# A change to a kernel

A Trainium2 kernel in raw Bass. Each change is traced through the code before it is run; then its result is given, and at the end why.

## The inputs

From the reference program:

~~~python
kernel_name = 'mk_vit_tower_d1_tok_img768_r4_5db87c'
~~~

The reference program's inputs, by name, type and shape:

~~~text
x: float32 [4, 3, 112, 112]
L0_tok_w: float32 [192, 3, 8, 8]
L0_tok_b: float32 [192]
L0_attn_qkv_w: float32 [576, 192]
L0_attn_qkv_b: float32 [576]
L0_attn_out_w: float32 [192, 192]
L0_attn_out_b: float32 [192]
L0_ffn_Wr: float32 [16, 192]
L0_ffn_W1: float32 [16, 192, 768]
L0_ffn_b1: float32 [16, 768]
L0_ffn_W2: float32 [16, 768, 192]
L0_ffn_b2: float32 [16, 192]
~~~

## The kernel

This version passes the check below. Parts that the changes do not touch are left out, as marked.

~~~python
from contextlib import ExitStack
import concourse.bass as bass
from concourse import mybir
F32 = mybir.dt.float32
BF16 = mybir.dt.bfloat16
U32 = mybir.dt.uint32
I32 = mybir.dt.int32
ALU = mybir.AluOpType
ACT = mybir.ActivationFunctionType
AX = mybir.AxisListType.X
P = 128
IMG = 4
TP = 98
NQ = 2 * TP
NT = 2 * IMG
TOK = NT * TP
D = 192
KC = 96
H, HD = 12, 16
PARTS = 3
STACK = (((0, 1, 2), (3, 4), (5,)), ((0, 3, 5), (1, 4), (2,)))
TILES = 3
XW, YW = 2 * NQ, NQ
LOW = 32
NE, FF = 16, 768
FC = FF // P
CAP = P
NOV = 12
ROW = D + 2
RING = 8
EOG = 4
LAST = NE - 1
W2R = FC * D + FC
XS_LOADS = ((0, 1), (1, 4), (4, 10), (10, 16))
AWAKE = {("A1", 0): 2, ("A3", 1): 4, ("S2", 1): 6,
         ("D1", 3): 4, ("D2", 3): 4, ("D3", 3): 14, ("E1", 3): 3, ("E2", 3): 10}
AWAKE_TOKENS = 6
AWAKE_COUNTS = 30
WARM_SCALES = 2
GROUP = 4
PROBS = 2 * GROUP
MAGIC = 12582912.0
BIG = 65536.0
LARGE = 1e30
EPS = 1e-5
BANKS = (5, 6, 7)
FILL_HEAD, FILL_TAIL = 4, 0
C_ID, C_MAGIC, C_EXPERT, C_E128, C_THR, C_TRI16, C_OVC, C_I12, C_LT = 0, 128, 140, 156, 172, 178, 434, 450, 462
C_PICK = C_LT + TP
C_N = C_PICK + H
# ... lines 51 to 69 left out
        done = 0
# ... lines 71 to 76 left out
    last, late = IMG - 1, IMG - 2
# ... lines 78 to 80 left out
def vit_block(nc, xp, wtok, tokb, wqkv, wout, wr, w1, w2, b2, consts, out):
    order = schedule()
    piece, free_from, users = {}, {bank: 0 for bank in BANKS}, {bank: 0 for bank in BANKS}
    for at, (kind, b, _) in enumerate(order):
# ... lines 85 to 92 left out
    with ExitStack() as ctx:
        def sb(name, shape, dt=F32):
            return ctx.enter_context(nc.sbuf_tensor(name, shape, dt))
        def sem(name):
            return ctx.enter_context(nc.semaphore(name))
        ps = ctx.enter_context(nc.psum_tensor("ps", [P, 8, 512], F32))
        halves_out = nc.dram_tensor("halves_out", (2 * TOK + (EOG + 1) * CAP, D), F32, kind="Internal").ap()
        slots = nc.dram_tensor("slots", ((NE + NOV) * CAP, ROW), F32, kind="Internal").ap()
        parts_out = nc.dram_tensor("parts_out", (IMG, PARTS, 2 * D, NQ), BF16, kind="Internal").ap()
# ... lines 102 to 128 left out
        parts = sb("parts", [P, PARTS, TILES * NQ], BF16)
        room = sb("room", [P, 3 * H * NQ])
# ... lines 131 to 143 left out
        rows = [sb(f"rows{k}", [TP, NT, ROW]) for k in range(2)]
# ... lines 145 to 147 left out
        second, lsum, second_exp = (sb(n, [TP, 2]) for n in ("second", "lsum", "second_exp"))
# ... lines 149 to 155 left out
        big = sb("big", [TP, 2, NE])
        sel = sb("sel", [TP, 2, 2, NE])
        slotf = sb("slotf", [TP, IMG, 2, 2])
        slotu = sb("slotu", [TP, IMG, 2, 2], U32)
        tokid = sb("tokid", [TP, 2, NT], U32)
        padrow = sb("padrow", [P, EOG + 1, ROW])
        ring1 = sb("ring1", [KC, RING, 2 * FF])
        ring2 = sb("ring2", [P, RING, W2R])
        ringb = sb("ringb", [P, RING, D])
        taken = [0]
        def view(width):
            taken[0] += width
            return room[:, taken[0] - width:taken[0]]
        xs = view(NE * ROW).rearrange("p (e c) -> p e c", e=NE)
        xsT = view(4 * CAP)[0:KC, :].rearrange("p (b k n) -> p b k n", b=2, k=2)
        hT = view(FC * CAP).rearrange("p (m n) -> p m n", m=FC)
        eo = view(2 * D).rearrange("p (b d) -> p b d", b=2)
        eog = view((EOG + 1) * D).rearrange("p (b d) -> p b d", b=EOG + 1)
        token_no = token_room[:, :]
        one_hot, last_id = pick_room[:, 0:TOK], pick_room[:, TOK:TOK + 2]
        split_in = [x_sb[:, 0:NT * D].rearrange("p (t d) -> p t d", t=NT), h]
        extra_cmp = view(NE * NE)[0:TP, :]
# ... lines 178 to 184 left out
        ident = con[:, C_ID:C_ID + P]
        con_in, x_in, wt_in, small_in, row_in, pad_in = (sem(n) for n in
            ("con_in", "x_in", "wt_in", "small_in", "row_in", "pad_in"))
        ring_in = [sem(f"ring_in{i}") for i in range(RING)]
# ... lines 189 to 199 left out
        part_stored = [sem(f"part_stored{p}") for p in range(PARTS)]
# ... lines 201 to 208 left out
        t_done, xsT_ready, w1_done, gelu_done, w2_done, eo_ready, eog_ready = (sem(n) for n in
            ("t_done", "xsT_ready", "w1_done", "gelu_done", "w2_done", "eo_ready", "eog_ready"))
        added = [sem(f"added{i}") for i in range(EOG)]
        numbered, ids_known, chosen = sem("numbered"), sem("ids_known"), sem("chosen")
        halves_in = [sem(f"halves_in{c}") for c in range(IMG)]
        last_sum, picked, summed, out_ready, out_done = (sem(n) for n in
            ("last_sum", "picked", "summed", "out_ready", "out_done"))
        acc_ready, counted, counts_read, extra_known, extra_scattered = (sem(n) for n in
            ("acc_ready", "counted", "counts_read", "extra_known", "extra_scattered"))
        extra_seen, extras_out = sem("extra_seen"), sem("extras_out")
        second_known, second_ready, gates_ready = sem("second_known"), sem("second_ready"), sem("gates_ready")
        extra_in, extra_turned, extra_x, extra_w1, extra_gelu, extra_w2, extra_sum, extra_out, extra_added = (
            sem(n) for n in ("extra_in", "extra_turned", "extra_x", "extra_w1", "extra_gelu", "extra_w2",
                             "extra_sum", "extra_out", "extra_added"))
        def load_of(e):
            return next(i for i, (first, end) in enumerate(XS_LOADS) if first <= e < end)
        block = ctx.enter_context(nc.Block())
        def bank_of(kind, b, i=0):
            return piece[kind, b, i][0]
        def bank_is_free(pe, kind, b, i=0):
            bank, turn, _ = piece[kind, b, i]
            if turn:
                pe.wait_ge(bank_read[bank], turn)
        def prob(n):
            return probs[n // GROUP % 2][:, n % GROUP]
        def computed(eng, kind, b, i=0):
            eng.wait_ge(misc_ready, piece[kind, b, i][2] + 1)
        def read_out(eng, kind, b, i=0):
            bank, turn, _ = piece[kind, b, i]
            eng.wait_ge(bank_read[bank], turn + 1)
        def freed_by(kind, b, i=0):
            return bank_read[piece[kind, b, i][0]]
        def side(e):
            return (e + e // LAST) % 2
        def extra_tiles(eng):
            eng.wait_ge(extra_known, 1)
            return eng.value_load(extra_id[0:1, NOV:NOV + 1], min_val=0, max_val=NOV)
        def later_tiles(eng, n, tile):
            with eng.If(n > 1):
                with eng.Fori(1, NOV) as i:
                    with eng.If(i < n):
                        tile(i)
        @block.sync
        def _(sp):
# ... lines 253 to 257 left out
            def load_first(e):
                r = e % RING
                sp.dma_start(ring1[:, r, :], w1[e]).then_inc(ring_in[r], 16)
            def load_second(e):
                r = e % RING
                sp.dma_start(ring2[:, r, :], w2[e]).then_inc(ring_in[r], 16)
                sp.dma_start(ringb[:, r, :], b2[e:e + 1, :].to_broadcast([P, D])).then_inc(ring_in[r], 16)
            def store_parts(b):
                for p in range(PARTS):
                    sp.wait_ge(part_ready, 2 * PARTS * b + 2 * p + 2)
                    sp.dma_start(parts_out[b, p].rearrange("(t p) n -> p t n", p=P),
                                 parts[:, p, :].rearrange("p (t n) -> p t n", t=TILES)).then_inc(part_stored[p], 16)
            def load_stacks(b):
                for p in range(PARTS):
                    sp.wait_ge(part_stored[p], 16 * (b + 1))
                    for i, stack in ((0, qst), (1, kst)):
                        for row in STACK[i][p]:
                            sp.dma_start(stack[HD * row:HD * (row + 1), b % 3, :, :],
                                         parts_out[b, p, D * i:D * (i + 1), :].rearrange("(f h) n -> f h n", h=H)
                                         ).then_inc(stack_in, 16)
# ... lines 278 to 300 left out
            for e in range(RING, NE):
                sp.wait_ge(eo_ready, e - RING + 1)
                load_first(e)
                load_second(e)
            def load_extra(i):
                e = sp.value_load(extra_id[0:1, bass.ds(i, 1)], min_val=0, max_val=NE - 1)
                sp.dma_start(ring1[:, 0, :], w1[bass.ds(e, 1), :, :].rearrange("e p f -> (e p) f")
                             ).then_inc(extra_in, 16)
                sp.dma_start(ring2[:, 0, :], w2[bass.ds(e, 1), :, :].rearrange("e p f -> (e p) f")
                             ).then_inc(extra_in, 16)
                sp.dma_start(ringb[:, 0, :], b2[bass.ds(e, 1), :].to_broadcast([P, D])).then_inc(extra_in, 16)
                sp.dma_start(xs[:, 0, :], slots[bass.ds(i * CAP + NE * CAP, CAP), :]).then_inc(extra_in, 16)
            n = extra_tiles(sp)
            with sp.If(n > 0):
                sp.wait_ge(eo_ready, RING + 1)
                sp.wait_ge(added[0], 16)
                sp.wait_ge(extra_scattered, 16 * 2 * NT)
                load_extra(0)
            def extra_tile(i):
                sp.wait_ge(extra_added, 16 * i)
                load_extra(i)
# ... lines 322 to 337 left out
        def image(ap, b):
            return ap.rearrange("p (k n) -> p k n", k=2)[:, :, NQ * b:NQ * (b + 1)]
# ... lines 340 to 358 left out
            def root(tiles, count):
                pool.wait_ge(var_ready, count)
                some = slice(tiles[0], tiles[-1] + 1)
                nc.gpsimd.tensor_tensor(rstd[:, some], var[:, some], power[:, some], ALU.pow).then_inc(rstd_ready, 1)
            pool_links = [2]
            def link(ins):
                pool_links[0] += 1
                ins.then_inc(pool_link, 1)
                pool.wait_ge(pool_link, pool_links[0])
# ... lines 368 to 407 left out
            def extra_tile(i):
                pool.wait_ge(extra_out, i + 1)
                pool.sem_inc(extra_seen, 1)
                nc.gpsimd.indirect_dma_start(
                    halves_out, bass.IndirectOffsetOnAxis(xs[:, 0, ROW - 1:ROW].bitcast(U32), axis=0),
                    eog[:, EOG, :], None).then_inc(extra_added, 16)
                pool.wait_ge(extra_added, 16 * i + 16)
# ... lines 415 to 418 left out
        def bring_group(act, group):
            act.wait_ge(pv_done, group + 1)
            b = group // 3
            if b >= 2:
                computed(act, "D1", b - 2, 1)
            nc.scalar.copy(oT[:, b % 2, group % 3, :],
                           ps[:, 4, 0:NQ]).then_inc(oT_ready, 1)
        @block.scalar
        def _(act):
# ... lines 428 to 432 left out
            for i in range(EOG):
                act.dma_start(slots[0:NE * CAP, :].rearrange("(t i p) c -> i p t c", i=EOG, p=CAP)[i],
                              padrow[:, i, :].unsqueeze(1).to_broadcast([P, NE // EOG, ROW])).then_inc(pad_in, 16)
            act.dma_start(slots[NE * CAP:(NE + NOV) * CAP, :].rearrange("(t p) c -> p t c", p=CAP),
                          padrow[:, EOG, :].unsqueeze(1).to_broadcast([P, NOV, ROW])).then_inc(pad_in, 16)
            act.wait_ge(con_in, 16)
            nc.scalar.copy(ltb[:, :], con[0:TP, C_LT:C_LT + TP]).then_inc(ltb_ready, 1)
            nc.scalar.activation(minus[:, :], ident, ACT.Copy, scale=-1.0).then_inc(minus_ready, 1)
            nc.scalar.copy(pick, con[:, C_PICK:C_PICK + H].unsqueeze(2).to_broadcast([P, H, TP])).then_inc(pick_ready, 1)
            for b in range(IMG):
# ... lines 443 to 445 left out
            def take_parts(b, p):
                for i, (at, width) in enumerate(((0, XW), (XW, YW))):
                    if p == 0:
                        computed(act, "A2", b, i)
                        if b:
                            for q in range(PARTS):
                                act.wait_ge(part_stored[q], 16 * b)
                    else:
                        act.wait_ge(rest_ready, 2 * (PARTS - 1) * b + 2 * (p - 1) + i + 1)
                    nc.scalar.copy(parts[:, p, at:at + width],
                                   ps[:, bank_of("A2", b, i), 0:width]).then_inc(part_ready, 1)
                    if p == PARTS - 1:
                        act.wait_ge(part_ready, 2 * PARTS * b + 2 * p + i + 1)
                        act.sem_inc(freed_by("A2", b, i), 1)
            for kind, b, s in order:
# ... lines 461 to 501 left out
                    read_out(act, "E2", b)
                    nc.scalar.activation(lexp[:, :, :], lg[:, :, :], ACT.Exp).then_inc(lexp_ready, 1)
                if kind == "G":
                    act.wait_ge(second_known, b + 1)
                    nc.scalar.activation(second_exp[:, :], second[:, :], ACT.Exp).then_inc(second_ready, 1)
            nc.scalar.activation(warm[:, 1:2], padrow[:, 0, 0:1], ACT.Gelu)
            def extra_tile(i):
                for m in range(FC):
                    act.wait_ge(extra_w1, FC * i + m + 1)
                    nc.scalar.activation(hT[:, m, :], ps[:, m % 4, 0:CAP], ACT.Gelu,
                                         bias=ring2[:, 0, FC * D + m:FC * D + m + 1]).then_inc(extra_gelu, 1)
                act.wait_ge(extra_w2, i + 1)
                nc.scalar.copy(warm[0:1, 1:2], con[0:1, 0:1])
            for e in range(NE):
                if e == RING:
                    n = extra_tiles(act)
                if e == LAST:
                    with act.If(n > 0):
                        act.wait_ge(w2_done, LAST)
                        extra_tile(0)
                    later_tiles(act, n, extra_tile)
                act.wait_ge(ring_in[e % RING], 48 * (e // RING + 1))
                for m in range(FC):
                    act.wait_ge(w1_done, FC * e + m + 1)
                    if m == 0 and e:
                        act.wait_ge(w2_done, e)
                    nc.scalar.activation(hT[:, m, :],
                                         ps[:, (FC * e + m) % 4, 0:CAP],
                                         ACT.Gelu, bias=ring2[:, e % RING, FC * D + m:FC * D + m + 1]
                                         ).then_inc(gelu_done, 1)
        @block.vector
        def _(dve):
            links = [0]
            def link(ins):
                links[0] += 1
                ins.then_inc(dve_link, 1)
                dve.wait_ge(dve_link, links[0])
            V = nc.vector
# ... lines 540 to 544 left out
            V.tensor_reduce(amax[:, 1:2], wt_sb[:, :], AX, ALU.max,
                            apply_absolute_value=True).then_inc(amax_ready, 1)
            dve.wait_ge(x_in, 16)
            V.tensor_reduce(amax[:, 0:1], x_sb[0:KC, :], AX, ALU.max,
                            apply_absolute_value=True).then_inc(amax_ready, 1)
            dve.wait_ge(amax_turned, 1)
            link(V.tensor_reduce(qs[:, 0:1], ps[0:2, 5, 0:KC], AX, ALU.max))
            link(V.tensor_scalar(qs[:, 1:2], qs[:, 0:1], 1e-8, 1.0 / 127.0, ALU.max, ALU.mult))
            V.tensor_scalar(qs[:, 2:4], con[0:2, C_ID:C_ID + 2], qs[:, 1:2], None, ALU.mult).then_inc(scale_diag, 1)
            dve.wait_ge(scale_spread, 1)
            link(V.tensor_copy(sc[:, 0:2], ps[:, 5, 256:258]))
# ... lines 556 to 558 left out
            halves = wt_sb[:, :].rearrange("p (k n) -> p k n", k=2)
            V.tensor_scalar(halves, halves, sc[0:KC, 4:5], 127.0, ALU.mult, ALU.min).then_inc(dve_link, 1)
            links[0] += 1
            for b in range(IMG):
# ... lines 563 to 565 left out
                if b == 0:
                    dve.wait_ge(dve_link, links[0] - 1)
                    link(V.tensor_scalar(halves, halves, -127.0, MAGIC, ALU.max, ALU.add))
                    V.tensor_scalar(wtq[:, :, :], halves, MAGIC, None, ALU.subtract).then_inc(weights_quantised, 1)
                else:
                    dve.wait_ge(dve_link, links[0])
                V.tensor_scalar(image(x_sb[0:KC, :], b), image(x_sb[0:KC, :], b), -127.0, MAGIC,
                                ALU.max, ALU.add).then_inc(clipped, 1)
            def embed(b):
                dve.wait_ge(tok_done, b + 1)
                V.scalar_tensor_tensor(h[:, 2 * b:2 * b + 2, :],
                                       ps[0:TP, b, 0:2 * D].rearrange("p (t d) -> p t d", t=2), sc[0:TP, 2:3],
                                       rowb[:, :].unsqueeze(1).to_broadcast([TP, 2, D]),
                                       ALU.mult, ALU.add).then_inc(h_ready, 1)
            def moments(tiles):
                for t in tiles:
                    last = V.bn_stats(stats[:, t, :], h[:, t, :])
                link(last)
                for t in tiles:
                    last = V.bn_aggr(mv[:, t, :], stats[:, t, :])
                link(last)
                some = slice(tiles[0], tiles[-1] + 1)
                V.tensor_scalar(var[:, some], mv[:, some, 1], EPS, None, ALU.add).then_inc(var_ready, 1)
            def normalise(tiles, dst, done):
                for t in tiles:
                    V.tensor_scalar(dst[:, t, 0:D], h[:, t, :], mv[:, t, 0:1], rstd[:, t:t + 1],
                                    ALU.subtract, ALU.mult).then_inc(done, 1)
            def over_experts(ap):
                return ap.unsqueeze(2).to_broadcast([TP, 2, NE])
            def constant(c):
                return con[0:TP, c:c + NE].unsqueeze(1).to_broadcast([TP, 2, NE])
            def choose(b):
# ... lines 598 to 613 left out
                V.tensor_tensor(lg[:, :, :], logits, over_experts(best[:, :, 0]),
                                ALU.subtract).then_inc(freed_by("E2", b), 1)
                V.tensor_tensor(second[:, :], best[:, :, 1], best[:, :, 0], ALU.subtract).then_inc(second_known, 1)
                dve.wait_ge(lexp_ready, b + 1)
                link(V.tensor_reduce(lsum[:, :], lexp[:, :, :], AX, ALU.add))
# ... lines 619 to 622 left out
            def place(b):
                t2 = slice(2 * b, 2 * b + 2)
                ranks = ps[0:TP, bank_of("E3", b), 0:2 * NE].rearrange("p (t e) -> p t e", t=2)
                link(V.tensor_scalar(big[:, :, :], ranks, float(CAP), BIG, ALU.is_ge, ALU.mult))
                V.tensor_tensor(rkv[:, t2, :], ranks, constant(C_E128), ALU.add).then_inc(freed_by("E3", b), 1)
                read_out(dve, "E3", b)
                link(V.tensor_tensor(big[:, :, :], big[:, :, :], rkv[:, t2, :], ALU.add))
                for k in range(2):
                    last = V.tensor_tensor(sel[:, k, :, :], oh[:, k, t2, :], big[:, :, :], ALU.mult)
                link(last)
                link(V.tensor_reduce(slotf[:, b, :, :], sel[:, :, :, :], AX, ALU.add))
                V.tensor_copy(slotu[:, b, :, :], slotf[:, b, :, :]).then_inc(slot_ready, 1)
            def first_norm(b):
                dve.wait_ge(rstd_ready, b + 1)
                normalise(range(2 * b, 2 * b + 2), xn1, xn1_ready)
# ... lines 638 to 645 left out
            for kind, b, i in order:
# ... lines 647 to 654 left out
                if kind == "N":
# ... lines 656 to 658 left out
                    maxima = ps[0:H, bank_of(kind, b), 0:NQ]
                    V.tensor_scalar(mxp[0:H, b % 2, :], maxima, -1.0, None, ALU.mult).then_inc(mxp_ready, 1)
                    dve.wait_ge(mxp_ready, 2 * b + 1)
                    V.scalar_tensor_tensor(mxp[LOW:LOW + H, b % 2, :], maxima, -1.0, mxp[0:H, b % 2, :], ALU.mult,
# ... lines 663 to 675 left out
                if kind == "D3":
                    computed(dve, kind, b)
                    V.tensor_tensor(h[:, 2 * b:2 * b + 2, :],
                                    ps[0:TP, bank_of(kind, b), 0:2 * D].rearrange("p (t d) -> p t d", t=2),
                                    h[:, 2 * b:2 * b + 2, :], ALU.add).then_inc(freed_by(kind, b), 1)
                    read_out(dve, kind, b)
                    moments(range(2 * b, 2 * b + 2))
# ... lines 683 to 686 left out
                    computed(dve, kind, b)
                    choose(b)
                if kind == "E3":
                    computed(dve, kind, b)
                    place(b)
            def bring_tokens(e):
                dve.wait_ge(t_done, e + 1)
                if e >= 2:
                    dve.wait_ge(w1_done, FC * (e - 1 + e // LAST))
                V.tensor_copy(xsT[:, side(e), :, :],
                              ps[0:KC, 6 + side(e), 0:2 * CAP].rearrange("p (k n) -> p k n", k=2)
                              ).then_inc(xsT_ready, 1)
            dve.wait_ge(counted, 1)
            cmp6 = extra_cmp[:, 0:NE * 6].rearrange("p (e j) -> p e j", j=6)
            V.tensor_tensor(cmp6, ps[0:TP, 4, 0:NE].unsqueeze(2).to_broadcast([TP, NE, 6]),
                                con[0:TP, C_THR:C_THR + 6].unsqueeze(1).to_broadcast([TP, NE, 6]),
                                ALU.is_gt).then_inc(counts_read, 1)
            def find_extra():
                of, upto, start = (extra_e[:, i, :] for i in range(3))
                dve.wait_ge(counts_read, 1)
                link(V.tensor_reduce(of, cmp6, AX, ALU.add))
                square = extra_cmp.rearrange("p (e f) -> p e f", e=NE)
                link(V.tensor_tensor(square, of.unsqueeze(1).to_broadcast([TP, NE, NE]),
                                     con[0:TP, C_TRI16:C_TRI16 + NE * NE].rearrange("p (e f) -> p e f", e=NE),
                                     ALU.mult))
                link(V.tensor_reduce(upto, square, AX, ALU.add))
                link(V.tensor_tensor(start, upto, of, ALU.subtract))
                link(V.scalar_tensor_tensor(start, start, float(CAP), con[0:TP, C_OVC:C_OVC + NE],
                                            ALU.mult, ALU.add))
                def all_tiles(ap):
                    return ap.unsqueeze(1).to_broadcast([TP, NT, NE])
                val, small = extra_val[:, 0, :, :], extra_val[:, 1, :, :]
                link(V.tensor_tensor(small, rkv[:, :, :], all_tiles(con[0:TP, C_E128:C_E128 + NE]), ALU.subtract))
                link(V.tensor_scalar(small, small, float(CAP), BIG, ALU.is_lt, ALU.mult))
                link(V.tensor_tensor(val, rkv[:, :, :], all_tiles(start), ALU.add))
                link(V.tensor_tensor(val, val, small, ALU.add))
                for k in range(2):
                    last = V.tensor_tensor(extra_sel[:, k, :, :], oh[:, k, :, :], val, ALU.mult)
                link(last)
                link(V.tensor_reduce(extra_slotf, extra_sel, AX, ALU.add))
                link(V.tensor_copy(extra_slot, extra_slotf))
                table = extra_cmp[0:1, 0:NOV * NE].rearrange("p (i e) -> p i e", i=NOV)
                link(V.tensor_tensor(table, upto[0:1, :].unsqueeze(1).to_broadcast([1, NOV, NE]),
                                     con[0:1, C_I12:C_I12 + NOV].unsqueeze(2).to_broadcast([1, NOV, NE]),
                                     ALU.is_le))
                link(V.tensor_reduce(extra_idf[:, 0:NOV], table, AX, ALU.add))
                link(V.tensor_scalar(extra_idf[:, 0:NOV], extra_idf[:, 0:NOV], float(NE - 1), None, ALU.min))
                link(V.tensor_copy(extra_idf[:, NOV:NOV + 1], upto[0:1, NE - 1:NE]))
                V.tensor_copy(extra_id, extra_idf).then_inc(extra_known, 1)
            def bring_extra(i):
                dve.wait_ge(extra_turned, i + 1)
                V.tensor_copy(xsT[:, 1, :, :],
                              ps[0:KC, 7, 0:2 * CAP].rearrange("p (k n) -> p k n", k=2)).then_inc(extra_x, 1)
            def add_bias(e):
                dve.wait_ge(w2_done, e + 1)
                dve.wait_ge(ring_in[e % RING], 48 * (e // RING + 1))
                return V.tensor_tensor(eo[:, side(e), :], ps[:, 4 + side(e), 0:D], ringb[:, e % RING, :], ALU.add)
            def extra_tile(i):
                dve.wait_ge(extra_w2, i + 1)
                V.tensor_tensor(eo[:, 1, :], ps[:, 5, 0:D], ringb[:, 0, :], ALU.add).then_inc(extra_sum, 1)
                dve.wait_ge(extra_sum, i + 1)
                V.tensor_scalar(eog[:, EOG, :], eo[:, 1, :], xs[:, 0, D:D + 1], None,
                                ALU.mult).then_inc(extra_out, 1)
            def later_tile(i):
                bring_extra(i)
                extra_tile(i)
            def pick_last():
                dve.wait_ge(numbered, 1)
                dve.wait_ge(xs_in[load_of(LAST)], 16)
                V.tensor_copy(one_hot, token_no.bitcast(I32)).then_inc(ids_known, 1)
                link(V.tensor_copy(last_id[:, 0:1], xs[:, LAST, ROW - 1:ROW].bitcast(U32)))
                link(V.tensor_scalar(last_id[:, 1:2], last_id[:, 0:1], float(TOK), float(-TOK), ALU.is_ge, ALU.mult))
                link(V.tensor_tensor(last_id[:, 0:1], last_id[:, 0:1], last_id[:, 1:2], ALU.add))
                dve.wait_ge(ids_known, 1)
                V.tensor_scalar(one_hot, one_hot, last_id[:, 0:1], xs[:, LAST, D:D + 1],
                                ALU.is_equal, ALU.mult).then_inc(chosen, 1)
            bring_tokens(0)
            for e in range(LAST):
                if e + 1 < LAST:
                    bring_tokens(e + 1)
                else:
                    with dve.If(n > 0):
                        bring_extra(0)
                    bring_tokens(LAST)
                if e == 0:
                    find_extra()
                if e == RING:
                    n = extra_tiles(dve)
                add_bias(e).then_inc(eo_ready, 1)
                dve.wait_ge(eo_ready, e + 1)
                dve.wait_ge(xs_in[load_of(e)], 16)
                if e >= EOG:
                    dve.wait_ge(added[e % EOG], 16 * (e // EOG))
                V.tensor_scalar(eog[:, e % EOG, :], eo[:, e % 2, :], xs[:, e, D:D + 1], None,
                                ALU.mult).then_inc(eog_ready, 1)
                if e == LAST - 3:
                    pick_last()
                if LAST - 3 - IMG <= e < LAST - 3:
                    two = slice(2 * (e - LAST + 3 + IMG), 2 * (e - LAST + 3 + IMG) + 2)
                    V.tensor_tensor(base[:, two, :], h[:, two, :], rows[0][:, two, 0:D],
                                    ALU.add).then_inc(base_ready, 1)
            with dve.If(n > 0):
                extra_tile(0)
            later_tiles(dve, n, later_tile)
            add_bias(LAST).then_inc(last_sum, 1)
            dve.wait_ge(base_ready, IMG)
            for c in range(IMG):
                two = slice(2 * c, 2 * c + 2)
                dve.wait_ge(halves_in[c], 32)
                for k in range(2):
                    V.tensor_tensor(base[:, two, :], base[:, two, :], split_in[k][:, two, :],
                                    ALU.add).then_inc(summed, 1)
                    dve.wait_ge(summed, 2 * c + k + 1)
                dve.wait_ge(picked, c + 1)
                V.tensor_tensor(base[:, two, :], base[:, two, :],
                                ps[0:TP, c, 0:2 * D].rearrange("p (t d) -> p t d", t=2),
                                ALU.add).then_inc(out_ready, 1)
        @block.tensor
        def _(pe):
            mm, tr = nc.tensor.matmul, nc.tensor.transpose
            def stay_awake(count, bank):
                for _ in range(count):
                    mm(ps[:, bank, :], con[:, 0:64].bitcast(BF16), con[:, 0:256].bitcast(BF16), start=True, stop=True)
            def warm_up(columns):
                mm(ps[:, 7, 0:columns], ones[:, :], con[:, 0:columns], start=True, stop=True)
            pe.wait_ge(con_in, 16)
            pe.wait_ge(amax_ready, 2)
            tr(ps[0:2, 5, 0:KC], amax[:, :], ident[0:KC, 0:KC]).then_inc(amax_turned, 1)
            pe.wait_ge(scale_diag, 1)
            mm(ps[:, 5, 256:258], ones[0:2, :], qs[:, 2:4], start=True, stop=True).then_inc(scale_spread, 1)
            for _ in range(WARM_SCALES):
                warm_up(4 * P)
# ... lines 819 to 850 left out
            for kind, b, s in order:
# ... lines 852 to 961 left out
                if kind == "E3":
# ... lines 963 to 969 left out
                    mm(ps[0:TP, bank, NE:2 * NE], onesb[:, :], acc[:, b, :], start=False,
                       stop=True).then_inc(misc_ready, 1)
            pe.wait_ge(acc_ready, IMG)
            mm(ps[0:TP, 4, 0:NE], onesb[:, :], acc[:, IMG, :], start=True, stop=True).then_inc(counted, 1)
            pe.wait_ge(counts_read, 1)
            stay_awake(AWAKE_COUNTS, FILL_TAIL)
            def turn_tokens(e):
                pe.wait_ge(xs_in[load_of(e)], 16)
                if e >= 2:
                    pe.wait_ge(xsT_ready, e - 1 + e // LAST)
                for k in range(2):
                    last = tr(ps[0:KC, 6 + side(e), CAP * k:CAP * (k + 1)], xs[:, e, KC * k:KC * (k + 1)], ident)
                last.then_inc(t_done, 1)
            def turn_extra(i):
                pe.wait_ge(extra_in, 64 * i + 64)
                for k in range(2):
                    last = tr(ps[0:KC, 7, CAP * k:CAP * (k + 1)], xs[:, 0, KC * k:KC * (k + 1)], ident)
                last.then_inc(extra_turned, 1)
            def extra_tile(i):
                pe.wait_ge(extra_x, i + 1)
                for m in range(FC):
                    if m >= 4:
                        pe.wait_ge(extra_gelu, FC * i + m - 3)
                    for k in range(2):
                        last = mm(ps[:, m % 4, 0:CAP], ring1[:, 0, FF * k + P * m:FF * k + P * (m + 1)],
                                  xsT[:, 1, k, :], start=(k == 0), stop=(k == 1))
                    last.then_inc(extra_w1, 1)
                for m in range(FC):
                    pe.wait_ge(extra_gelu, FC * i + m + 1)
                    last = mm(ps[:, 5, 0:D], hT[:, m, :], ring2[:, 0, D * m:D * (m + 1)],
                              start=(m == 0), stop=(m == FC - 1))
                last.then_inc(extra_w2, 1)
            def later_tile(i):
                turn_extra(i)
                extra_tile(i)
            turn_tokens(0)
            for e in range(NE):
                r = e % RING
                if e == RING:
                    n = extra_tiles(pe)
                pe.wait_ge(ring_in[r], 48 * (e // RING + 1))
                pe.wait_ge(xsT_ready, e + 1)
                for m in range(FC):
                    if FC * e + m >= 4:
                        pe.wait_ge(gelu_done, FC * e + m - 3)
                    for k in range(2):
                        last = mm(ps[:, (FC * e + m) % 4, 0:CAP],
                                  ring1[:, r, FF * k + P * m:FF * k + P * (m + 1)], xsT[:, side(e), k, :],
                                  start=(k == 0), stop=(k == 1))
                    last.then_inc(w1_done, 1)
                if e + 1 == LAST:
                    with pe.If(n > 0):
                        pe.wait_ge(xsT_ready, LAST - 1)
                        turn_extra(0)
                if e + 1 < NE:
                    turn_tokens(e + 1)
                if e >= 2:
                    pe.wait_ge(eo_ready, e - 1 + e // LAST)
                for m in range(FC):
                    pe.wait_ge(gelu_done, FC * e + m + 1)
                    last = mm(ps[:, 4 + side(e), 0:D], hT[:, m, :], ring2[:, r, D * m:D * (m + 1)],
                              start=(m == 0), stop=(m == FC - 1))
                last.then_inc(w2_done, 1)
                if e + 1 == LAST:
                    with pe.If(n > 0):
                        pe.wait_ge(eo_ready, LAST - 1)
                        extra_tile(0)
                    later_tiles(pe, n, later_tile)
            pe.wait_ge(chosen, 1)
            pe.wait_ge(last_sum, 1)
            pe.wait_ge(gelu_done, FC * NE)
            for t in range(NT):
                last = mm(ps[0:TP, t // 2, D * (t % 2):D * (t % 2 + 1)], one_hot[:, TP * t:TP * (t + 1)],
                          eo[:, side(LAST), :], start=True, stop=True)
                if t % 2:
                    last.then_inc(picked, 1)
def constants():
    import numpy as np
    c = np.zeros((P, C_N), np.float32)
    p = np.arange(P)
    c[:, C_ID:C_ID + P] = np.eye(P)
    c[:, C_MAGIC] = -MAGIC
    e = np.arange(NE)
    c[:, C_EXPERT:C_EXPERT + NE] = e
    for h in range(H):
        c[(h, LOW + h), C_PICK + h] = 1.0
    c[:, C_E128:C_E128 + NE] = CAP * e
    c[:, C_THR:C_THR + 6] = CAP * np.arange(1, 7)
    c[:, C_TRI16:C_TRI16 + NE * NE] = (e[None, :] <= e[:, None]).reshape(-1)
    c[:, C_OVC:C_OVC + NE] = (NE - 1) * CAP - CAP * e
    c[:, C_I12:C_I12 + NOV] = np.arange(NOV)
    c[:, C_LT:C_LT + TP] = p[:, None] < np.arange(TP)[None, :]
    return c
def kernel(**inputs):
# ... lines 1064 to 1068 left out
    def chunks(m):
        return m.reshape(2, KC, m.shape[1]).transpose(1, 0, 2)
    def padded(m, bias=0.0):
        rows = np.zeros((P, 2, m.shape[1]), np.float32)
        rows[0:KC] = chunks(m)
        rows[KC, 0] = bias
        return rows
    x = a["x"].reshape(IMG, 3, 14, 8, 14, 8).transpose(1, 3, 5, 0, 2, 4).reshape(D, TOK)
    w1 = a["L0_ffn_W1"].reshape(NE, 2, KC, FF).transpose(0, 2, 1, 3).reshape(NE, KC, 2 * FF)
    w2 = a["L0_ffn_W2"].reshape(NE, FC, P, D).transpose(0, 2, 1, 3).reshape(NE, P, FC * D)
    b1 = a["L0_ffn_b1"].reshape(NE, FC, P).transpose(0, 2, 1)
    order = np.arange(3 * D)
    order[:2 * D] = order[:2 * D].reshape(2, H, HD).transpose(0, 2, 1).reshape(-1)
    qkv_w, qkv_b = a["L0_attn_qkv_w"][order], a["L0_attn_qkv_b"][order]
    data = {
# ... lines 1084 to 1096 left out
    for name, v in data.items():
        v = np.ascontiguousarray(v)
        arrays[name] = v
        args.append(nc.dram_tensor(name, v.shape, mb.dt.from_np(v.dtype), kind="ExternalInput").ap())
    args.append(nc.dram_tensor("out", (TOK, D), mb.dt.float32, kind="ExternalOutput").ap())
# ... lines 1102 to 1105 left out
~~~

## The check

Each version is built for the chip and then run in the instruction-level simulator with its race detector on. The run must end, and the outputs must be finite and agree with the reference within bounds. A version can fail by a data race, a semaphore race, a deadlock, NaN or inf, wrong values, a read of memory that it has not written, or a refusal by the build. The simulator fills memory that was never written with NaN and refuses most reads of bytes that still belong to an earlier tile.

## Change 1, to the kernel above

~~~diff
--- before.py
+++ after.py
@@ -31,6 +31,9 @@
 EOG = 4
 LAST = NE - 1
 W2R = FC * D + FC
+HALF = P // 2
+PAIRS = FC // 2
+W1R = PAIRS * 3 * P
 XS_LOADS = ((0, 1), (1, 4), (4, 10), (10, 16))
 AWAKE = {("A1", 0): 2, ("A3", 1): 4, ("S2", 1): 6,
          ("D1", 3): 4, ("D2", 3): 4, ("D3", 3): 14, ("E1", 3): 3, ("E2", 3): 10}
@@ -159,16 +162,18 @@
         slotu = sb("slotu", [TP, IMG, 2, 2], U32)
         tokid = sb("tokid", [TP, 2, NT], U32)
         padrow = sb("padrow", [P, EOG + 1, ROW])
-        ring1 = sb("ring1", [KC, RING, 2 * FF])
+        ring1 = sb("ring1", [P, RING, W1R])
         ring2 = sb("ring2", [P, RING, W2R])
         ringb = sb("ringb", [P, RING, D])
+        hT = sb("hT", [P, 2, FC, CAP])
         taken = [0]
         def view(width):
             taken[0] += width
             return room[:, taken[0] - width:taken[0]]
         xs = view(NE * ROW).rearrange("p (e c) -> p e c", e=NE)
-        xsT = view(4 * CAP)[0:KC, :].rearrange("p (b k n) -> p b k n", b=2, k=2)
-        hT = view(FC * CAP).rearrange("p (m n) -> p m n", m=FC)
+        xsT = view(6 * CAP).rearrange("p (b k n) -> p b k n", b=3, k=2)
+        extra_hT = (parts[:, :, :].rearrange("p q n -> p (q n)")[:, 0:2 * FC * CAP].bitcast(F32)
+                    .rearrange("p (m n) -> p m n", m=FC))
         eo = view(2 * D).rearrange("p (b d) -> p b d", b=2)
         eog = view((EOG + 1) * D).rearrange("p (b d) -> p b d", b=EOG + 1)
         token_no = token_room[:, :]
@@ -215,6 +220,7 @@
             ("last_sum", "picked", "summed", "out_ready", "out_done"))
         acc_ready, counted, counts_read, extra_known, extra_scattered = (sem(n) for n in
             ("acc_ready", "counted", "counts_read", "extra_known", "extra_scattered"))
+        halves_done, extra_halves = sem("halves_done"), sem("extra_halves")
         extra_seen, extras_out = sem("extra_seen"), sem("extras_out")
         second_known, second_ready, gates_ready = sem("second_known"), sem("second_ready"), sem("gates_ready")
         extra_in, extra_turned, extra_x, extra_w1, extra_gelu, extra_w2, extra_sum, extra_out, extra_added = (
@@ -238,8 +244,13 @@
             eng.wait_ge(bank_read[bank], turn + 1)
         def freed_by(kind, b, i=0):
             return bank_read[piece[kind, b, i][0]]
-        def side(e):
-            return (e + e // LAST) % 2
+        def hidden_bank(pair, odd):
+            return 2 * (pair % 2) + odd
+        def extra_hidden_bank(pair, odd):
+            return (2, 0, 4)[pair] + odd
+        summed_halves = ps[:, 4, 0:D], ps[:, 5, 0:D]
+        extra_summed_halves = ps[:, 0, 0:D], ps[:, 1, 0:D]
+        turned = ps[:, 6:8, 0:CAP].rearrange("p h (k n) -> p k h n", k=2)
         def extra_tiles(eng):
             eng.wait_ge(extra_known, 1)
             return eng.value_load(extra_id[0:1, NOV:NOV + 1], min_val=0, max_val=NOV)
@@ -505,30 +516,32 @@
                     act.wait_ge(second_known, b + 1)
                     nc.scalar.activation(second_exp[:, :], second[:, :], ACT.Exp).then_inc(second_ready, 1)
             nc.scalar.activation(warm[:, 1:2], padrow[:, 0, 0:1], ACT.Gelu)
-            def extra_tile(i):
+            def extra_first(i):
+                for p in range(PARTS):
+                    act.wait_ge(part_stored[p], 16 * IMG)
                 for m in range(FC):
-                    act.wait_ge(extra_w1, FC * i + m + 1)
-                    nc.scalar.activation(hT[:, m, :], ps[:, m % 4, 0:CAP], ACT.Gelu,
+                    act.wait_ge(extra_w1, FC * i + 2 * (m // 2) + 2)
+                    nc.scalar.activation(extra_hT[:, m, :], ps[:, extra_hidden_bank(m // 2, m % 2), 0:CAP], ACT.Gelu,
                                          bias=ring2[:, 0, FC * D + m:FC * D + m + 1]).then_inc(extra_gelu, 1)
-                act.wait_ge(extra_w2, i + 1)
+            def later_tile(i):
+                extra_first(i)
+                act.wait_ge(extra_w2, 2 * i + 2)
                 nc.scalar.copy(warm[0:1, 1:2], con[0:1, 0:1])
             for e in range(NE):
                 if e == RING:
                     n = extra_tiles(act)
                 if e == LAST:
                     with act.If(n > 0):
-                        act.wait_ge(w2_done, LAST)
-                        extra_tile(0)
-                    later_tiles(act, n, extra_tile)
+                        extra_first(0)
                 act.wait_ge(ring_in[e % RING], 48 * (e // RING + 1))
                 for m in range(FC):
-                    act.wait_ge(w1_done, FC * e + m + 1)
-                    if m == 0 and e:
-                        act.wait_ge(w2_done, e)
-                    nc.scalar.activation(hT[:, m, :],
-                                         ps[:, (FC * e + m) % 4, 0:CAP],
+                    act.wait_ge(w1_done, FC * e + 2 * (m // 2) + 2)
+                    if m == 0 and e >= 2:
+                        act.wait_ge(w2_done, 2 * (e - 1))
+                    nc.scalar.activation(hT[:, e % 2, m, :], ps[:, hidden_bank(PAIRS * e + m // 2, m % 2), 0:CAP],
                                          ACT.Gelu, bias=ring2[:, e % RING, FC * D + m:FC * D + m + 1]
                                          ).then_inc(gelu_done, 1)
+            later_tiles(act, n, later_tile)
         @block.vector
         def _(dve):
             links = [0]
@@ -690,11 +703,10 @@
                     computed(dve, kind, b)
                     place(b)
             def bring_tokens(e):
-                dve.wait_ge(t_done, e + 1)
+                dve.wait_ge(t_done, 2 * e + 2)
                 if e >= 2:
-                    dve.wait_ge(w1_done, FC * (e - 1 + e // LAST))
-                V.tensor_copy(xsT[:, side(e), :, :],
-                              ps[0:KC, 6 + side(e), 0:2 * CAP].rearrange("p (k n) -> p k n", k=2)
+                    dve.wait_ge(w1_done, FC * (e - 1))
+                V.tensor_copy(xsT[:, e % 2, :, :].rearrange("p k (h n) -> p k h n", h=2), turned
                               ).then_inc(xsT_ready, 1)
             dve.wait_ge(counted, 1)
             cmp6 = extra_cmp[:, 0:NE * 6].rearrange("p (e j) -> p e j", j=6)
@@ -735,17 +747,23 @@
                 V.tensor_copy(extra_id, extra_idf).then_inc(extra_known, 1)
             def bring_extra(i):
                 dve.wait_ge(extra_turned, i + 1)
-                V.tensor_copy(xsT[:, 1, :, :],
-                              ps[0:KC, 7, 0:2 * CAP].rearrange("p (k n) -> p k n", k=2)).then_inc(extra_x, 1)
+                V.tensor_copy(xsT[:, 2, :, :], ps[:, 6, 0:2 * CAP].rearrange("p (k n) -> p k n", k=2)
+                              ).then_inc(extra_x, 1)
             def add_bias(e):
-                dve.wait_ge(w2_done, e + 1)
+                upper, lower = summed_halves
+                dve.wait_ge(w2_done, 2 * e + 2)
                 dve.wait_ge(ring_in[e % RING], 48 * (e // RING + 1))
-                return V.tensor_tensor(eo[:, side(e), :], ps[:, 4 + side(e), 0:D], ringb[:, e % RING, :], ALU.add)
+                link(V.tensor_tensor(eo[:, e % 2, :], upper, ringb[:, e % RING, :], ALU.add))
+                return V.tensor_tensor(eo[:, e % 2, :], eo[:, e % 2, :], lower, ALU.add)
             def extra_tile(i):
-                dve.wait_ge(extra_w2, i + 1)
-                V.tensor_tensor(eo[:, 1, :], ps[:, 5, 0:D], ringb[:, 0, :], ALU.add).then_inc(extra_sum, 1)
-                dve.wait_ge(extra_sum, i + 1)
-                V.tensor_scalar(eog[:, EOG, :], eo[:, 1, :], xs[:, 0, D:D + 1], None,
+                upper, lower = extra_summed_halves
+                dve.wait_ge(eog_ready, LAST)
+                dve.wait_ge(extra_w2, 2 * i + 2)
+                V.tensor_tensor(eo[:, 0, :], upper, ringb[:, 0, :], ALU.add).then_inc(extra_sum, 1)
+                dve.wait_ge(extra_sum, 2 * i + 1)
+                V.tensor_tensor(eo[:, 0, :], eo[:, 0, :], lower, ALU.add).then_inc(extra_sum, 1)
+                dve.wait_ge(extra_sum, 2 * i + 2)
+                V.tensor_scalar(eog[:, EOG, :], eo[:, 0, :], xs[:, 0, D:D + 1], None,
                                 ALU.mult).then_inc(extra_out, 1)
             def later_tile(i):
                 bring_extra(i)
@@ -761,13 +779,13 @@
                 V.tensor_scalar(one_hot, one_hot, last_id[:, 0:1], xs[:, LAST, D:D + 1],
                                 ALU.is_equal, ALU.mult).then_inc(chosen, 1)
             bring_tokens(0)
+            bring_tokens(1)
             for e in range(LAST):
-                if e + 1 < LAST:
-                    bring_tokens(e + 1)
+                if e + 2 < NE:
+                    bring_tokens(e + 2)
                 else:
                     with dve.If(n > 0):
                         bring_extra(0)
-                    bring_tokens(LAST)
                 if e == 0:
                     find_extra()
                 if e == RING:
@@ -975,72 +993,115 @@
             stay_awake(AWAKE_COUNTS, FILL_TAIL)
             def turn_tokens(e):
                 pe.wait_ge(xs_in[load_of(e)], 16)
-                if e >= 2:
-                    pe.wait_ge(xsT_ready, e - 1 + e // LAST)
+                if e:
+                    pe.wait_ge(xsT_ready, e)
                 for k in range(2):
-                    last = tr(ps[0:KC, 6 + side(e), CAP * k:CAP * (k + 1)], xs[:, e, KC * k:KC * (k + 1)], ident)
-                last.then_inc(t_done, 1)
+                    for half, rows in enumerate((slice(0, HALF), slice(HALF, P))):
+                        last = tr(ps[:, 6 + half, HALF * k:HALF * (k + 1)], xs[rows, e, HALF * k:HALF * k + P],
+                                  ident[rows, rows])
+                        if k:
+                            last.then_inc(t_done, 1)
+            def hidden_thirds(r, pair, blocks, tokens, halves):
+                for third in range(2):
+                    at = P * (3 * pair + third)
+                    for i, rows, k in ((0, slice(0, HALF), third), (1, slice(HALF, P), 1 - third)):
+                        last = mm(blocks[i], ring1[rows, r, at:at + P], tokens[rows, k, :],
+                                  start=(third == 0), stop=False)
+                        if third:
+                            last.then_inc(halves, 1)
+            def hidden_last_third(r, pair, blocks, tokens, halves, count, done):
+                at = P * (3 * pair + 2)
+                pe.wait_ge(halves, 2 * count)
+                mm(blocks[1], ring1[0:HALF, r, at:at + P], tokens[0:HALF, 0, :], start=False, stop=True).then_inc(done, 1)
+                mm(blocks[0], ring1[HALF:P, r, at:at + P], tokens[HALF:P, 1, :], start=False, stop=True).then_inc(done, 1)
+            def second(out_halves, hidden, r, m, done):
+                for out_half, rows in zip(out_halves, (slice(0, HALF), slice(HALF, P))):
+                    last = mm(out_half, hidden[rows, m, :], ring2[rows, r, D * m:D * (m + 1)],
+                              start=(m == 0), stop=(m == FC - 1))
+                    if m == FC - 1:
+                        last.then_inc(done, 1)
             def turn_extra(i):
                 pe.wait_ge(extra_in, 64 * i + 64)
                 for k in range(2):
-                    last = tr(ps[0:KC, 7, CAP * k:CAP * (k + 1)], xs[:, 0, KC * k:KC * (k + 1)], ident)
+                    last = tr(ps[:, 6, CAP * k:CAP * (k + 1)], xs[:, 0, HALF * k:HALF * k + P], ident)
                 last.then_inc(extra_turned, 1)
-            def extra_tile(i):
+            def extra_first(i):
                 pe.wait_ge(extra_x, i + 1)
-                for m in range(FC):
-                    if m >= 4:
-                        pe.wait_ge(extra_gelu, FC * i + m - 3)
-                    for k in range(2):
-                        last = mm(ps[:, m % 4, 0:CAP], ring1[:, 0, FF * k + P * m:FF * k + P * (m + 1)],
-                                  xsT[:, 1, k, :], start=(k == 0), stop=(k == 1))
-                    last.then_inc(extra_w1, 1)
+                blocks = [[ps[:, extra_hidden_bank(j, odd), 0:CAP] for odd in range(2)] for j in range(PAIRS)]
+                tokens = xsT[:, 2, :, :]
+                hidden_thirds(0, 0, blocks[0], tokens, extra_halves)
+                hidden_thirds(0, 1, blocks[1], tokens, extra_halves)
+                hidden_last_third(0, 0, blocks[0], tokens, extra_halves, PAIRS * i + 1, extra_w1)
+                hidden_thirds(0, 2, blocks[2], tokens, extra_halves)
+                hidden_last_third(0, 1, blocks[1], tokens, extra_halves, PAIRS * i + 2, extra_w1)
+                hidden_last_third(0, 2, blocks[2], tokens, extra_halves, PAIRS * i + 3, extra_w1)
+            def extra_second(i):
                 for m in range(FC):
                     pe.wait_ge(extra_gelu, FC * i + m + 1)
-                    last = mm(ps[:, 5, 0:D], hT[:, m, :], ring2[:, 0, D * m:D * (m + 1)],
-                              start=(m == 0), stop=(m == FC - 1))
-                last.then_inc(extra_w2, 1)
+                    second(extra_summed_halves, extra_hT, 0, m, extra_w2)
             def later_tile(i):
                 turn_extra(i)
-                extra_tile(i)
+                extra_first(i)
+                extra_second(i)
+            def first_thirds(e, j):
+                pair = PAIRS * e + j
+                if pair >= 2:
+                    pe.wait_ge(gelu_done, 2 * (pair - 1))
+                hidden_thirds(e % RING, j, [ps[:, hidden_bank(pair, odd), 0:CAP] for odd in range(2)],
+                              xsT[:, e % 2, :, :], halves_done)
+            def first_last_third(e, j):
+                pair = PAIRS * e + j
+                hidden_last_third(e % RING, j, [ps[:, hidden_bank(pair, odd), 0:CAP] for odd in range(2)],
+                                  xsT[:, e % 2, :, :], halves_done, pair + 1, w1_done)
+            def second_two(e, j):
+                for m in (2 * j, 2 * j + 1):
+                    if m == 0 and e:
+                        pe.wait_ge(eo_ready, e)
+                    pe.wait_ge(gelu_done, FC * e + m + 1)
+                    second(summed_halves, hT[:, e % 2, :, :], e % RING, m, w2_done)
             turn_tokens(0)
             for e in range(NE):
-                r = e % RING
                 if e == RING:
                     n = extra_tiles(pe)
-                pe.wait_ge(ring_in[r], 48 * (e // RING + 1))
+                if e == LAST:
+                    with pe.If(n > 0):
+                        pe.wait_ge(gelu_done, FC * LAST)
+                        pe.wait_ge(eo_ready, LAST - 1)
+                        extra_first(0)
+                        pe.wait_ge(extra_gelu, FC)
+                pe.wait_ge(ring_in[e % RING], 48 * (e // RING + 1))
                 pe.wait_ge(xsT_ready, e + 1)
-                for m in range(FC):
-                    if FC * e + m >= 4:
-                        pe.wait_ge(gelu_done, FC * e + m - 3)
-                    for k in range(2):
-                        last = mm(ps[:, (FC * e + m) % 4, 0:CAP],
-                                  ring1[:, r, FF * k + P * m:FF * k + P * (m + 1)], xsT[:, side(e), k, :],
-                                  start=(k == 0), stop=(k == 1))
-                    last.then_inc(w1_done, 1)
+                first_thirds(e, 0)
+                first_thirds(e, 1)
+                first_last_third(e, 0)
+                if e:
+                    second_two(e - 1, 0)
+                first_last_third(e, 1)
+                if e + 1 < NE:
+                    turn_tokens(e + 1)
+                first_thirds(e, 2)
+                if e:
+                    second_two(e - 1, 1)
+                first_last_third(e, 2)
                 if e + 1 == LAST:
                     with pe.If(n > 0):
-                        pe.wait_ge(xsT_ready, LAST - 1)
+                        pe.wait_ge(xsT_ready, NE)
                         turn_extra(0)
-                if e + 1 < NE:
-                    turn_tokens(e + 1)
-                if e >= 2:
-                    pe.wait_ge(eo_ready, e - 1 + e // LAST)
-                for m in range(FC):
-                    pe.wait_ge(gelu_done, FC * e + m + 1)
-                    last = mm(ps[:, 4 + side(e), 0:D], hT[:, m, :], ring2[:, r, D * m:D * (m + 1)],
-                              start=(m == 0), stop=(m == FC - 1))
-                last.then_inc(w2_done, 1)
-                if e + 1 == LAST:
-                    with pe.If(n > 0):
-                        pe.wait_ge(eo_ready, LAST - 1)
-                        extra_tile(0)
-                    later_tiles(pe, n, later_tile)
+                if e:
+                    second_two(e - 1, 2)
+            with pe.If(n > 0):
+                pe.wait_ge(gelu_done, FC * NE)
+                extra_second(0)
+            pe.wait_ge(eo_ready, LAST)
+            later_tiles(pe, n, later_tile)
+            for j in range(PAIRS):
+                second_two(LAST, j)
             pe.wait_ge(chosen, 1)
             pe.wait_ge(last_sum, 1)
             pe.wait_ge(gelu_done, FC * NE)
             for t in range(NT):
                 last = mm(ps[0:TP, t // 2, D * (t % 2):D * (t % 2 + 1)], one_hot[:, TP * t:TP * (t + 1)],
-                          eo[:, side(LAST), :], start=True, stop=True)
+                          eo[:, LAST % 2, :], start=True, stop=True)
                 if t % 2:
                     last.then_inc(picked, 1)
 def constants():
@@ -1074,7 +1135,10 @@
         rows[KC, 0] = bias
         return rows
     x = a["x"].reshape(IMG, 3, 14, 8, 14, 8).transpose(1, 3, 5, 0, 2, 4).reshape(D, TOK)
-    w1 = a["L0_ffn_W1"].reshape(NE, 2, KC, FF).transpose(0, 2, 1, 3).reshape(NE, KC, 2 * FF)
+    thirds = a["L0_ffn_W1"].reshape(NE, 3, HALF, PAIRS, 2, P).transpose(1, 4, 0, 2, 3, 5)
+    upper = np.stack([thirds[0, 0], thirds[1, 0], thirds[0, 1]], axis=3)
+    lower = np.stack([thirds[2, 1], thirds[1, 1], thirds[2, 0]], axis=3)
+    w1 = np.concatenate([upper, lower], axis=1).reshape(NE, P, W1R)
     w2 = a["L0_ffn_W2"].reshape(NE, FC, P, D).transpose(0, 2, 1, 3).reshape(NE, P, FC * D)
     b1 = a["L0_ffn_b1"].reshape(NE, FC, P).transpose(0, 2, 1)
     order = np.arange(3 * D)
~~~

### Trace

1. The hunks in order.
 - Constants: HALF=64, PAIRS=3, W1R=3·3·128=1152.
 - `ring1` becomes [128,8,1152]. `hT` is its own [128,2,6,128] tensor. `xsT` has three sides on 128 partitions. `extra_hT` aliases `parts`.
 - New semaphores `halves_done` and `extra_halves`. `side` goes; bank maps, `summed_halves` (4,5), `extra_summed_halves` (0,1) and `turned` (6,7) arrive.
 - ACT: Gelu waits and banks; extra tile 0 split; later tiles moved after the loop.
 - DVE: `bring_tokens`, `bring_extra`, `add_bias`, `extra_tile`, loop lead of two.
 - PE: half-row transposes, thirds, split second product, new order.
 - Host: `w1` repacked.

2. Space. `ring1` goes from 8·1536·4=49152 to 8·1152·4=36864 B per partition; `hT` adds 6144 B. The net is a drop of 6144 B. In `room`, xs 3104 + xsT 768 + eo 384 + eog 960 + extra_cmp 256 = 5472 of 7056 floats, less than before. The later views (left out) shift down by the same 512.

3. Transposed layout. `tr(ps[:, 6 + half, 64k:64k+64], xs[rows, e, 64k:64k+128], ident[rows, rows])`: input [64,128], identity [64,64], output [128,64]. For k=1 the columns are 64..191, inside ROW=194. `turned` goes to p,k,h,n, so token 64h+n lands correctly. Upper partitions hold feature thirds 0 (k=0) and 1 (k=1); lower ones hold 1 (k=0) and 2 (k=1).

4. Weights against that. FF splits as (pair, odd, 128), so m=2·pair+odd. Block 0 gets upper k=0 (third 0), upper k=1 (third 1), then lower k=1 (third 2). Its stored pieces are `thirds[0,0]`, `thirds[1,0]`, and lower's third entry `thirds[2,0]`. Block 1 gets lower k=1 (`thirds[2,1]`), lower k=0 (`thirds[1,1]`), upper k=0 (`thirds[0,1]`). All match, and stack axis 3 gives offset 128·(3·pair+third). The values agree.

5. Do two row tiles write one bank together? The Trainium skill's PSUM page says different row tiles writing one bank × quadrant collide. In `hidden_thirds` upper writes bank b and lower b+1. The swap in `hidden_last_third` is preceded by `pe.wait_ge(halves, 2 * count)`. For pair 0 of e=0 this is halves_done≥2, although pair 1's thirds are already issued. Could pair 1's increments fill it? The TensorE page states that matmuls complete in program order, so the first two increments are pair 0's. Pair 47 waits 96=2·48. Closed.

6. Other bank pairs. `second` always sends upper to 4 and lower to 5; transposes use 6 and 7. Bank reuse for hidden blocks: pair 2 (bank 0) waits gelu_done≥2; pair 45 waits 88, which is 2·44, both reads of pair 43. Before the experts, `stay_awake` on bank 0 and the count on bank 4 use all 128 rows, so neither can run beside a half tile. Accumulation groups open together sit in separate banks, so no start flag clears another's bits.

7. Bank 7 at e=0 is new for `turn_tokens(0)`. PE first waits `counts_read`, which DVE raises after its whole ordered loop. ACT's bank reads in that loop feed products PE has already consumed, as far as the printed part shows. The schedule lines are left out.

8. ACT counts. Each pair gives two `w1_done`, six per expert. Gelu m=4 of e=7 waits 42+6=48. `hT[:, e % 2]` at e=2 waits w2_done≥2, expert 0's second product; at e=15, 28, expert 13's. Both are correct.

9. Does the main loop deadlock? e=0: PE issues thirds 0,1 and last thirds 0,1, then `turn_tokens(1)` needs xsT_ready≥1. DVE's `bring_tokens(1)` wants t_done 4, then follows. DVE trip 0 wants t_done 6 and w1_done 6; from DVE and ACT, PE trip 1 needs only xsT_ready 2 and gelu_done 4, 6 before turning expert 2. `second_two(0,0)` has no eo wait. Middle e=7: PE needs xsT_ready 8 (DVE trip 5) and eo_ready 6, whose w2_done 12 was issued in PE trip 6. Last: `bring_tokens(15)` in DVE trip 13 wants t_done 32, issued in PE trip 14 before `turn_extra`. No cycle.

10. DVE buffers. `bring_tokens(15)` waits w1_done 84, the last use of side 1 by expert 13. `add_bias` links its first result before the in-place second add, and each add has just one PSUM operand. PE's next m=0 waits eo_ready, freeing 4 and 5. `add_bias` is never inside an If, so Python's `links` count stays equal to the semaphore.

11. Extra tile 0. PE trip 14 waits xsT_ready 16 before overwriting bank 6; `extra_in` 64 depends on eo_ready 9 and slot 0 finished by expert 8. DVE trip 14 fills `xsT[:, 2]`. PE trip 15 waits gelu_done 90 and eo_ready 14, so banks 0–3 and 4–5 are read out before the extra blocks in (2,3), (0,1), (4,5). `extra_gelu` 6 then frees them before `first_thirds(15,0)` and `second_two(14,0)`. ACT reaches its extra section after Gelu 14. Closed for both order and banks.

12. Is `extra_hT` legal and free? 2·6·128=1536 bf16 of 1764 gives 768 floats = 6·128. The store DMAs read `parts`; ACT waits `part_stored[p]` ≥ 64 = 16·4 for each part. Whoever forms the rests for p=1,2 is unprinted, but ACT has already waited its `rest_ready` for the last image. The first PE read waits `extra_gelu`.

13. Extra finish. `extra_second(0)` uses banks 0,1 after gelu_done 96. DVE writes `eo[:, 0]` after eog_ready 15, so expert 14's read is over, and the final product reads `eo[:, 1]`. `extra_sum` moves 1, 2, then 3, 4 for i=1; `extra_w2` wants 4. `extra_in` 128 for i=1 follows extra_added 16, hence extra_out, hence DVE's reads of banks 0,1 and PE's read of `extra_hT`. PE waits eo_ready 15 before later tiles take banks 4,5. ACT's later tiles come after Gelu 15, which PE has already passed.

14. Tail. `second_two(15, j)` waits eo_ready 15, already reachable. DVE's `add_bias(LAST)` follows the extra reads, so `last_sum` also covers banks 0,1 before the output products. PE's local name `second` hides the outer tensor only within the PE function; no printed PE line uses that tensor.

15. Weighing: nothing was followed to a failure. The riskiest new access is the crossing last third into a bank that the other row tile filled; `pe.wait_ge(halves, 2 * count)` closes it. Next is `extra_hT` over `parts`, closed by the `part_stored` waits. A residual doubt lies with unprinted lines. The forecast is a pass.

Verdict before the run: it passes the check (chance of passing: 83 in 100).

### Result

The version passed the check. It also gave the right result on a Trainium2 chip.

## Why change 1 passed

A near version failed with a data race:

~~~text
RaceCondition: Single-core race (core 0)
WRITE(room) without proper synchronization with prior op READ(room) which is DVE instruction #320, but this WRITE is only synchronized with DVE instructions through #319.
Prior Instruction I-1955 : DVE TensorScalarPtr wait:S[added2]>=48 out=[dt.float32@room_set+4640:[[7056, 128], [1, 192]]] in=[dt.float32@room_set+3872:[[7056, 128], [1, 192]], dt.float32@room_set+2908:[[7056, 128], [1, 1]]] op0=AluOpType.mult reverse0=False op1=AluOpType.bypass reverse1=False apply_transpose=False is_tensor_scalar_addr=False is_scalar_tensor_tensor=False is_tensor_tensor_scan=False negate_second_output=False  update:S[eog_ready]++1
[cut]
~~~

From that version to this one:

~~~diff
--- before.py
+++ after.py
@@ -758,4 +758,5 @@
             def extra_tile(i):
                 upper, lower = extra_summed_halves
+                dve.wait_ge(eog_ready, LAST)
                 dve.wait_ge(extra_w2, 2 * i + 2)
                 V.tensor_tensor(eo[:, 0, :], upper, ringb[:, 0, :], ALU.add).then_inc(extra_sum, 1)
~~~

The quiet risk is the sum tile of the overflow path. The old `extra_tile` wrote `eo[:, 1, :]`. The new one writes `eo[:, 0, :]`, which expert 14 also uses, since 14 % 2 = 0.

In the near version, `extra_w2` does not order that write behind expert 14's scaling. It comes from PE after Gelu and `extra_gelu`, and nothing on that path needs `eog_ready` 15. The message fits: `S[added2]>=48` is 16·(14 // 4). Output 4640 is 4256 + 2·192, so eog slot 2. Input 2908 is 14·194 + 192, and input 3872 is the start of `eo[:, 0, :]`. The prior read is therefore expert 14's `V.tensor_scalar`. The cut message does not show the writer; the first add of `extra_tile` is the likely one.

`dve.wait_ge(eog_ready, LAST)` closes this: `eog_ready` rises once per expert 0 to 14, so 15 means that read has completed. The deciding rule, from the message and the place of the added wait, is that the checker wants an ordering even between two instructions of DVE. The Trainium skill's VectorE page measures only a stale read after a write there, so chip harm from this write after a read is not run.

The other new risk, two row tiles in one bank, is closed within a pair by `pe.wait_ge(halves, 2 * count)` and in-order matmul completion.

The trace in hindsight. The forecast was right. Step 13 decided the near fault: it placed the `eo[:, 0]` write after `eog_ready` 15, and the near run confirms that the wait is needed. Step 15 ranked the crossed row tiles and `extra_hT` higher and left this reuse out. One sentence of step 6 is false: it says that `second` always sends upper to 4 and lower to 5, but `extra_second` passes `extra_summed_halves`, so there it sends them to banks 0 and 1, as step 13 says. The forecast is unharmed, since upper and lower still go to different banks. The recounted values agree: room 5472 of 7056, 96 for pair 47, `w1_done` 84, `t_done` 32, `gelu_done` 90. Step 6 rests on unprinted shapes of `onesb` and `acc` for its 128 rows; for bank 4 the printed wait on `counts_read` closes it anyway. Step 7 rests on the left-out schedule lines, as it says, and steps 12 and 14 lean on unprinted lines in part. The pass settles those doubts for the checker, and the chip gave the right result.

To carry over. When a rewrite moves a scratch write to another half of a double buffer, find the last reader of that half, even on the same VectorE queue, and name the completion wait that covers that reader rather than the instruction before it.
